# A change to a kernel

A Trainium2 kernel in raw Bass. Each change is traced through the code before it is run; then its result is given, and at the end why.

## The inputs

From the reference program:

~~~python
kernel_name = 'mk_adaln_attn_ffn_d2_seqx_r8_0fa919'
~~~

The reference program's inputs, by name, type and shape:

~~~text
x: float32 [16, 128, 128]
cond_8: float32 [16, 8]
L0_cond_skill_gate: float32 [8, 128, 512]
L0_cond_skill_up: float32 [8, 128, 512]
L0_cond_skill_down: float32 [8, 512, 128]
L0_cond_shared_gate: float32 [128, 512]
L0_cond_shared_up: float32 [128, 512]
L0_cond_shared_down: float32 [512, 128]
L0_attn_key_in: float32 [256, 4, 128]
L0_attn_value_in: float32 [256, 4, 128]
L0_attn_ln_g: float32 [128]
L0_attn_ln_b: float32 [128]
L0_attn_Wu: float32 [256, 128]
L0_attn_bu: float32 [256]
L0_attn_Wv: float32 [256, 128]
L0_attn_bv: float32 [256]
L0_attn_Wb: float32 [128, 128]
L0_attn_bb: float32 [128]
L0_attn_qqw: float32 [128]
L0_attn_qqb: float32 [128]
L0_attn_qkw: float32 [128]
L0_attn_qkb: float32 [128]
L0_attn_lqw: float32 [128]
L0_attn_lqb: float32 [128]
L0_attn_lkw: float32 [128]
L0_attn_lkb: float32 [128]
L0_attn_Wo: float32 [128, 256]
L0_attn_bo: float32 [128]
L0_attn_w_rel: float32 [127]
L0_cond2_W_base: float32 [128, 128]
L0_cond2_b_base: float32 [128]
L0_cond2_As: float32 [8, 16, 128]
L0_cond2_Bs: float32 [8, 128, 16]
L0_ffn_w_gate: float32 [384, 128]
L0_ffn_w_up: float32 [384, 128]
L0_ffn_w_down: float32 [128, 384]
L1_cond_weight: float32 [8, 128, 128]
L1_cond_mask: float32 [128, 128]
L1_cond_bias: float32 [128]
L1_attn_weight_q: float32 [128, 128]
L1_attn_weight_k: float32 [128, 128]
L1_attn_weight_v: float32 [128, 128]
L1_attn_theta: float32 [128]
L1_cond2_W_up: float32 [8, 256, 128]
L1_cond2_b_up: float32 [8, 256]
L1_cond2_W_gate: float32 [8, 256, 128]
L1_cond2_b_gate: float32 [8, 256]
L1_cond2_W_down: float32 [8, 128, 256]
L1_cond2_b_down: float32 [8, 128]
L1_ffn_sim_matrix: float32 [128, 16]
L1_ffn_gates: float32 [16]
L1_ffn_q_proj: float32 [16, 128, 128]
L1_ffn_k_proj: float32 [16, 128, 128]
L1_ffn_v_proj: float32 [16, 128, 128]
L1_ffn_o_proj: float32 [16, 128, 128]
~~~

## The kernel

This version passes the check below. Parts that the changes do not touch are left out, as marked.

~~~python
from contextlib import ExitStack
import numpy as np
import concourse.bass as bass
from concourse import mybir
F32 = mybir.dt.float32
F16 = mybir.dt.float16
BF16 = mybir.dt.bfloat16
I32 = mybir.dt.int32
I16 = mybir.dt.int16
U16 = mybir.dt.uint16
ALU = mybir.AluOpType
ACT = mybir.ActivationFunctionType
X_AX = mybir.AxisListType.X
NB, S, D = 16, 128, 128
# ... lines 15 to 39 left out
LANES = [
# ... lines 41 to 43 left out
    (("mean", 4), ("vvmm", 4), ("turn0", 1), ("turnw0", 1), ("qkvmm", 12)),
    (("varmm", 4), ("ppmm", 4), ("logits", 4), ("turnw", 3), ("scores", 4)),
# ... lines 46 to 48 left out
    (("ret_a", 1), ("fw_hi", 3), ("wbot", 8), ("l16", 4), ("sig_gates", 1), ("sigmoid", 4), ("sig_top", 2), ("gated16", 3), ("z", 4), ("x5", 4), ("qv_out", 8)),
    (("aw_hi", 1), ("xn_hi", 4), ("sig16", 5), ("vv", 4), ("sqr", 4), ("exp", 16)),
    (("route_exp", 2), ("theta", 1), ("q_sh", 4), ("sq", 4), ("rt_exp", 3), ("ptt", 4)),
    (("x_hi", 4), ("wt16", 1), ("wts0", 1), ("wts", 3), ("ot_hi", 3)),
    (("gated", 48), ("weff", 4), ("sin", 32), ("fw_lo", 3), ("k", 4), ("g", 8), ("x1", 4), ("l_max", 4), ("l_lo", 4),
     ("ff_max", 24), ("gate16", 4), ("gated_ff", 5), ("ot_ff", 4), ("o_lo", 12), ("x2", 4), ("pp", 4), ("w2", 2), ("weighed", 64), ("zw", 16)),
    (("xg", 4), ("kadd", 4), ("l_hi", 4), ("gated16_0", 1), ("o_max", 4), ("o_hi", 12), ("x4", 4), ("zlo", 64)),
    (("q", 4), ("sn", 1), ("part_max", 5), ("x3_lo", 4), ("rs", 4)),
    (("cent", 4), ("whole_max", 5), ("z_lo", 4), ("nm", 8)),
    (("const", 2), ("sh_lo", 2), ("sim_sq", 1), ("ffs", 4), ("k_out", 4)),
    (("x_lo", 4), ("xq", 4), ("quant", 12), ("ot_lo", 3)),
    (("route", 30), ("router", 114), ("rw", 3), ("done", 4)),
# ... lines 61 to 74 left out
    def wait_ge(self, name, value):
        of, begin = home(name)
        if self.met.get(of, 0) < begin + value:
            self.met[of] = begin + value
            self.e.wait_ge(self.by_home(of), begin + value)
# ... lines 80 to 82 left out
    def next(self):
        self.n += 1
        return self.sems(self.name)
def program(nc, A, out):
    with ExitStack() as ctx:
# ... lines 88 to 90 left out
        def S(name):
            of, begin = home(name)
            assert begin >= newest.get(of, 0), name
            newest[of] = begin
            raised[name] = raised.get(name, 0) + 1
            return by_home(of)
# ... lines 97 to 100 left out
        BK = [ctx.enter_context(nc.psum_tensor(f"bk{i}", [128, 512], F32)) for i in range(8)]
# ... lines 102 to 121 left out
        FW16 = sb("FW16", [128, 2, 9, 128], F16)
# ... lines 123 to 132 left out
        EIX = sb("EIX", [128, 2, 16], I32)
# ... lines 134 to 183 left out
                ex[6:6] = [("var", g - 1, 0)]
                ex[4:4] = [("mean", g - 1, 0)]
            if g == 3:
                ex[3:3] = [("rs", 1, 0)]
                ex[2:2] = [("rs", 0, 0)]
            order += ex
        NU = len(order)
        SPLITS = {1: (0,), 2: (1, 2), 3: (3,), 4: (4, 5), 5: (6,), 6: (7, 8), 7: (9,), 8: (10, 11), 9: (12,), 10: (13, 14), 11: (15,)}
        real = [k for k in range(NU) if order[k][0] in ("sh", "ex")]
        idx = {k: u for u, k in enumerate(real)}
        UNITS = len(real)
        SHARED, NS = 16, len(slots)
        FULL = 12
        def slot(u):
            n = u - SHARED
            i = n % NS
            return slots[i], f"gx{i}", n // NS + (2 if i < 8 - STAGES else 1 if i < STAGES else 0) + 1
        def spent(u):
            return ("down", u + 1) if u < FULL else ("h_lo", u - FULL + 1)
        def pair(k):
            return BK[2 * (k % 3)], BK[2 * (k % 3) + 1]
        def pair_free(k):
            kind, a, _ = order[k]
            return {"mean": ("cent", a + 1), "var": ("var", a + 1), "rs": ("xg", a + 1)}.get(kind) or ("gated", idx[k] + 1)
        ROOT = 12
        ROUTED, EXP_IN, WEIGHTS, BIASES = 13, 15, 24, 30
        PREP = {"bsc": 1, "kr": 2, "aw": 3, "th": 4, "sn": 5, "on3": 11, "bv": 14, "fq": 21}
        ROUTER, EXP_RT, LOGITS_RT = 38, 17, 12
        Q_AT, Q_STEPS = (0, 1, 2, 3, 0), (2, 4, 6, 9, 12)
        SMF = SM[:, :, :].rearrange("p a b -> p (a b)")
        LNS, SNS = SM[:, 34, :], SM[:, 35, :]
        SNT = sm(21)
        SIG = sm(22)
        BSW = big(4)
        _, U0, U1, BASE, _, QQ = (big(j) for j in range(6))
        XF = X16[:, :, :].rearrange("p a n -> p (a n)").bitcast(F32)
        QK = XF
        VT = WK[:, :, :].rearrange("p a n -> p (a n)").rearrange("p (t f) -> p t f", t=16)
        U = [U0, U1]
        xnv = [XH[:, h, :].rearrange("p (m t) -> p t m", t=16) for h in range(2)]
        qqv = QQ.rearrange("p (m t) -> p t m", t=16)
        qkv = QK.rearrange("p (m t) -> p t m", t=16)
        KT = BASE.rearrange("p (t n) -> p t n", t=16)
        PROJ = {"base": (512, "bb", BASE), "u0": (0, "bu0", U0), "u1": (128, "bu1", U1)}
        LT = XF
        MX = QS
        SLW = RQ[:, 4:5]
        U2 = RQ[:, 5:6]
        U3 = RQ[:, 6:7]
        P16 = RB[:, :].bitcast(F16).rearrange("p (h n) -> p h n", h=2)
        L16 = QT[:, 0:1024].bitcast(I16)
        LH = [WK[:, 0, 1024 * i:1024 * i + 1024].bitcast(F16) for i in range(2)]
        UP = [big(j) for j in range(3)]
        GT = [big(j) for j in range(3, 6)]
        G16 = [WK[:, 0, 0:1024].bitcast(I16), WK[:, 0, 1024:2048].bitcast(I16), WK[:, 1, 0:1024].bitcast(I16)]
        S16 = [WK[:, 1, 1024:2048].bitcast(U16), QT[:, 0:1024].bitcast(U16), QT[:, 1024:2048].bitcast(U16)]
        U16Q = [RC[:, 1024 * j:1024 * j + 1024].bitcast(I16) for j in range(3)]
        OH = [[UP[j][:, 1024 * i:1024 * i + 1024].bitcast(F16) for i in range(2)] for j in range(3)]
        pieces = [(0, slice(0, 1024)), (0, slice(1024, 2048)), (1, slice(0, 2048)), (2, slice(0, 2048))]
        GALL = WK[:, :, :].rearrange("p a n -> p (a n)")[:, 0:3072].bitcast(I16)
        FOLD = [GALL, PK0T[:, 0:1536].bitcast(I16), WEFF[:, 0:768].bitcast(I16), WEFF[:, 768:1152].bitcast(I16), WEFF[:, 1152:1344].bitcast(I16)]
        GTOP, STOP, S16TOP = QS[:, 36:37], QS[:, 37:38], QS[:, 38:39].bitcast(U16)[:, 0:1]
        pieces_s = [(0, slice(0, 1024)), (0, slice(1024, 2048)), (1, slice(0, 2048)), (2, slice(0, 1024)), (2, slice(1024, 2048))]
        def rq(i):
            return RQ[:, i:i + 1]
        C2W = [WEFF[:, CE * i:CE * i + CE] for i in range(2)] + [PK0T[:, CE * i:CE * i + CE] for i in range(2)]
        C2W += [STG[:, i // 2, CE * (i % 2):CE * (i % 2) + CE] for i in range(4)] + [RC[:, CE * i:CE * i + CE] for i in range(8)]
        X3H, Z3H = (big(i).bitcast(F16).rearrange("p (c h n) -> p c h n", c=4, h=2) for i in (0, 1))
        PT, VV = big(2), big(3)
        ATT16 = [AW16[:, 0, 256 + 128 * h:384 + 128 * h] for h in range(2)]
        WV16 = [AW16[:, h, 512:640] for h in range(2)]
        X5 = big(4)
        HALVED = (12, 13, 14, 15, 4, 5, 6, 7)
        GU = {b: (QT if b < 8 else RC)[:, 512 * (b % 4):512 * (b % 4) + 512] for b in HALVED}
        GU16 = {b: C2W[b][:, 0:512].bitcast(F16).rearrange("p (h n) -> p h n", h=2) for b in HALVED}
        X4H = {c: big(5)[:, 512 * c:512 * c + 512].bitcast(F16).rearrange("p (h n) -> p h n", h=2) for c in (1, 3)}
        SU = [WK[:, 0, 256 * i:256 * i + 256] for i in range(3)]
        HG = [WK[:, 1, 256 * i:256 * i + 256] for i in range(3)]
        XSQ = big(0)
# ... lines 263 to 269 stand in the diff
        wd = [nc.dram_tensor(f"expert_weights{c}", (16, 512), F32, kind="Internal") for c in range(4)]
        ID16 = AW16[:, 0, 0:128]
        W2 = AW16[:, 0, 128:256].rearrange("p (t e) -> p t e", e=32)
        WT16 = AW16[0:32, 1, 0:512]
        SEL = FW16[0:32, :, :, :].rearrange("p a k n -> p (a k n)")[:, 0:2048]
        def r16(i):
            o = 768 + 256 * (i % 5)
            return WK[:, i // 5, o:o + 256].rearrange("p (t e) -> p t e", e=16)
        RW = r16(6)
        QP, KP, VS = big(0), big(1), big(2)
        OT16 = big(3).bitcast(F16).rearrange("p (h n) -> p h n", h=2)
        ZB = big(5)
        zf = [ZB[:, 512 * i:512 * i + 512] for i in range(4)]
        ZH = X16[:, :, :].rearrange("p a (r n) -> p r a n", n=512)
        PP = WK[:, 0, :]
        PTT = X5
        NM, SS, RS = (sm(31 + i) for i in range(3))
        NI, LAG = 64, 3
        attention = {16 * c + LAG + 16 + d: (c, i) for c in range(3) for i, d in enumerate((0, 2, 4, 1))}
        attention[60] = (3, 3)
        plan = {}
        for c in range(3):
            for n in range(16):
                plan.setdefault(16 * c + LAG + 21 + n, []).append((c, n // 4, n % 4))
        STEPS = NI + LAG
        groups = [x for k in sorted(plan) for x in plan[k]]
        WO = WEFF[:, :]
        BK_T = (BK[0], BK[1], BK[2], BK[5])
# ... lines 298 to 304 stand in the diff
            return BK[(0, 1)[e1] if e1 < 2 else 6 + e1 % 2]
        def tensor(e):
            q = Eng(e, by_home)
            q.wait_ge("const", 1)
            for _ in range(14):
                e.matmul(BK[7][:, 0:128], ONES[:, :], ONES[:, :], start=True, stop=True)
            q.wait_ge("x_hi", 1)
            for _ in range(4):
                e.matmul(BK[7][:, 0:128], ONES[:, :], ONES[:, :], start=True, stop=True)
            def up(k):
                kind, a, j = order[k]
                u = idx[k]
                if k >= 3:
                    q.wait_ge(*pair_free(k - 3))
                if kind == "sh":
                    q.wait_ge("sh_lo", j // 2 + 1)
                    q.wait_ge("x_lo", a + 1)
                else:
                    w, sem, fills = slot(u)
                    w = w.bitcast(F16)
                    q.wait_ge(sem, 16 * fills)
                    q.wait_ge("x_lo", 4)
                for half, bank in enumerate(pair(k)):
                    if kind == "sh":
                        for n, (wp, xp) in enumerate(PASSES):
                            o = wp * 1536 + 384 * j + 128 * half
                            t = e.matmul(bank[:, :], W16[:, o:o + 128], X16[:, xp, cc(a)], start=(n == 0), stop=(n == 2))
                    else:
                        for jj in range(4):
                            for n, (wp, xp) in enumerate(PASSES):
                                o = 1536 * wp + 512 * half + 128 * jj
                                t = e.matmul(bank[:, bb_(jj)], w[:, o:o + 128], X16[:, xp, bb_(a)], start=(n == 0), stop=(n == 2))
                t.then_inc(S("up"), 1)
            def down(k):
# ... lines 339 to 341 left out
                bank = BK[6 + g % 2]
                if u < FULL:
# ... lines 344 to 347 left out
                    t = e.matmul(bank[:, :], SHW[:, o:o + 128], hf[u % 3], start=(j == 0), stop=(j == 3), skip_group_check=True)
                elif kind == "sh":
# ... lines 350 to 352 left out
                    for n, (wp, xp) in enumerate(PASSES):
                        o = wp * 1536 + 384 * j + 256
                        t = e.matmul(bank[:, :], W16[:, o:o + 128], H16[:, u % 3, xp, :], start=(j == 0 and n == 0), stop=(j == 3 and n == 2), skip_group_check=True)
                else:
# ... lines 357 to 360 left out
                    for jj in range(4):
                        for n, (wp, xp) in enumerate(PASSES):
                            o = 1536 * wp + 1024 + 128 * jj
                            t = e.matmul(bank[:, bb_(a % 4)], w[:, o:o + 128], H16[:, u % 3, xp, bb_(jj)], start=(j == 0 and jj == 0 and n == 0), stop=(j == 1 and jj == 3 and n == 2), skip_group_check=True)
                t.then_inc(S("down"), 1)
            def mean(c, bank):
                q.wait_ge("const", 2)
                q.wait_ge("q", c + 1)
                e.matmul(bank[:, :], ONESK[:, :], QT[:, cc(c)], start=True, stop=True).then_inc(S("mean"), 1)
            def var(c, bank):
                q.wait_ge("sq", c + 1)
                for i in range(4):
                    t = e.matmul(bank[:, i:i + 1], SQ[:, bb_(4 * c + i)], ONESK[:, 0:1], start=True, stop=True)
                if c == 2:
                    q.wait_ge("prep", PREP["sn"])
                    t = e.matmul(bank[:, 16:32], ONES[:, :], sm(20), start=True, stop=True)
                t.then_inc(S("varmm"), 1)
            def rstd(c, bank):
                q.wait_ge("diag", c + 1)
                e.matmul(bank[:, :], ONES[:, :], SQ[:, cc(c)], start=True, stop=True).then_inc(S("rstd"), 1)
# ... lines 381 to 494 left out
            for _ in range(11):
                e.matmul(BK[6][:, :], FW16[:, 0, 0, :], FW16[:, 0, 0:4, :], start=True, stop=True)
            for p in range(24):
# ... lines 498 to 504 left out
                for n, (wp, xp) in enumerate(PASSES):
                    t = e.matmul(BK[p % 7][:, :], FW16[:, wp, 3 * wi + j, :], LH[xp][:, cc(c)], start=(n == 0), stop=(n == 2))
# ... lines 507 to 510 left out
            for _ in range(8):
                e.matmul(BK[6][:, :], FW16[:, 0, 0, :], FW16[:, 0, 0:4, :], start=True, stop=True)
            quant_turn(4)
            for _ in range(6):
                e.matmul(BK[6][:, :], FW16[:, 0, 0, :], FW16[:, 0, 0:4, :], start=True, stop=True)
            for j in range(3):
                for c in range(4):
# ... lines 518 to 521 left out
                    for n, (wp, xp) in enumerate(PASSES):
                        t = e.matmul(BK[c][:, :], FW16[:, wp, 6 + j, :], OH[j][xp][:, cc(c)], start=(j == 0 and n == 0), stop=(j == 2 and n == 2))
# ... lines 524 to 531 left out
            def zmm(c):
                q.wait_ge("x3", c + 1)
                q.wait_ge("mix_lo", 2)
                q.wait_ge(*(("z_lo", c) if c else ("x2", 1)))
# ... lines 536 to 547 left out
            def ppmm(c):
                q.wait_ge("z_lo", c + 1)
                q.wait_ge(*(("pp", c) if c else ("x2", 3)))
# ... lines 551 to 554 left out
            def x4mm(c):
                q.wait_ge("vv", c + 1)
                q.wait_ge("pp", c + 1)
                q.wait_ge(*(("x4", c) if c else ("x2", 4)))
                for i in range(4):
                    t = e.matmul(BK[3][:, bb_(i)], VV[:, bb_(4 * c + i)], PT[:, bb_(4 * c + i)], start=True, stop=True)
                t.then_inc(S("x4mm"), 1)
            def mlp_up(b):
                if b in HALVED:
                    q.wait_ge("c2_lo", HALVED.index(b) + 1)
                    q.wait_ge("x4_lo", b // 8 + 1)
                else:
                    q.wait_ge(f"c2w{b}", 16)
                    q.wait_ge("x4", b // 4 + 1)
                q.wait_ge(*(("hid", 2 * (b - 1)) if b >= 2 else ("x3_lo", 3 + b)))
                for i in range(4):
                    if b in HALVED:
                        for n, (wp, xp) in enumerate(PASSES):
                            t = e.matmul(BK[6 + b % 2][:, bb_(i)], GU16[b][:, wp, bb_(i)], X4H[b // 4][:, xp, bb_(b % 4)], start=(n == 0), stop=(n == 2))
                    else:
                        t = e.matmul(BK[6 + b % 2][:, bb_(i)], C2W[b][:, bb_(i)], XT[:, bb_(b)], start=True, stop=True)
                t.then_inc(S("mlp_up"), 1)
            def mlp_down(b):
                q.wait_ge("hid", 2 * (b + 1))
                q.wait_ge(f"c2w{b}", 32 if b in HALVED else 16)
                if b % 4 == 0:
                    q.wait_ge(*(("x3_lo", 1 + b // 4) if b < 8 else ("x5", b // 4 - 1)))
                for i in range(2):
# ... lines 583 to 592 stand in the diff
                for t_ in range(4 * c, 4 * c + 4):
                    t = e.matmul(bank[:, 256 + t_:257 + t_], XSQ[:, bb_(t_)], ONES[:, 0:1], start=True, stop=True)
# ... lines 595 to 601 stand in the diff
            def spread_weights(e1):
                q.wait_ge("sel", 16)
                q.wait_ge("wt16", 1)
                q.wait_ge(*(("router", ROUTER) if e1 == 0 else ("wt16", 1) if e1 == 1 else ("hid", 32) if e1 < 4 else ("weighed", e1 - 1)))
                e.matmul(bank_w(e1)[:, :], SEL[:, bb_(e1)], WT16, start=True, stop=True).then_inc(S("spread"), 1)
            for job, n in ((x3mm, 0), (x3mm, 1), (x3mm, 2), (zmm, 0), (vvmm, 0), (x3mm, 3), (zmm, 1), (vvmm, 1), (ppmm, 0), (vvmm, 2), (zmm, 2),
                           (ppmm, 1), (x4mm, 0), (vvmm, 3), (zmm, 3), (ppmm, 2), (x4mm, 1), (mlp_up, 0), (ppmm, 3), (mlp_up, 1), (x4mm, 2),
                           (mlp_up, 2), (mlp_down, 0), (mlp_up, 3), (mlp_down, 1), (x4mm, 3)):
                job(n)
# ... lines 611 to 636 stand in the diff
                    for i, (wp, xp) in enumerate(SPLIT):
                        wo = (m * 16 + e1) * 128
                        t = e.matmul(BK[m][:, :], P16[:, wp, wo:wo + 128], ZH[:, n % 4, xp, :], start=(e1 == 0 and i == 0), stop=(e1 == 15 and i == 2))
                    if e1 == 15:
                        t.then_inc(S("qkvmm"), 1)
                if e1 == 0 and c:
                    q.wait_ge("qv_out", 2 * c)
                wo = (32 + e1) * 128
                for b in range(4):
                    for i, (wp, xp) in enumerate(SPLIT):
                        t = e.matmul(BK[2][:, bb_(b)], ZH[:, n % 4, xp, bb_(b)], P16[:, wp, wo:wo + 128], start=(e1 == 0 and b == 0 and i == 0), stop=(e1 == 15 and b == 3 and i == 2), skip_group_check=True)
                if e1 == 15:
                    t.then_inc(S("qkvmm"), 1)
                else:
                    t.then_inc(S("prod_q"), 1)
            def attend(c, i):
                if i == 0:
                    q.wait_ge("qv_out", 2 * c + 1)
                    q.wait_ge("k_out", c + 1)
                    q.wait_ge(*(("ot_lo", c) if c else ("wts", 1)))
                    for b in range(4):
                        t = e.matmul(BK[4][:, bb_(b)], QP[:, bb_(4 * c + b)], KP[:, bb_(4 * c + b)], start=True, stop=True)
                    t.then_inc(S("scores"), 1)
                elif i == 1:
                    q.wait_ge("turned", c + 1)
                    for b in range(4):
                        q.wait_ge("exp", 4 * c + (b + 1 if c == 3 else 4))
                        t = e.transpose(BK[5][:, bb_(b)], PP[:, bb_(4 * c + b)], pk1("ident"))
                    t.then_inc(S("pttmm"), 1)
                elif i == 2:
                    q.wait_ge("ptt", c + 1)
                    q.wait_ge("qv_out", 2 * c + 2)
                    for b in range(4):
                        t = e.matmul(BK[4][:, bb_(b)], VS[:, bb_(4 * c + b)], PTT[:, bb_(4 * c + b)], start=True, stop=True)
                    t.then_inc(S("otmm"), 1)
                else:
                    q.wait_ge(*((("ptt", c), ("wts", 3))[c == 0]))
                    for b in range(4):
                        t = e.transpose(BK[5][:, bb_(b)], XT[:, bb_(4 * c + b)], pk1("ident"))
                    t.then_inc(S("xtmm"), 1)
            def output(n):
                c, b, g = groups[n]
                q.wait_ge("ot_lo", c + 1)
                q.wait_ge(*(("acc", 4 * (n - 2)) if n >= 3 else ("wts", 3)))
                for i, (wp, xp) in enumerate(PASSES):
                    t = e.matmul(bank_o(n)[:, :], OT16[:, xp, bb_(4 * c + b)], P16[:, wp, 6144 + 512 * g:6656 + 512 * g], start=(i == 0), stop=(i == 2))
                t.then_inc(S("prod_o"), 1)
            n = 0
# ... lines 685 to 692 stand in the diff
                    product(k - LAG)
                if k in attention:
                    attend(*attention[k])
                for _ in plan.get(k, ()):
                    output(n)
                    n += 1
            attend(3, 0)
            output(43)
            output(44)
            attend(3, 1)
            output(45)
            attend(3, 2)
            def weighed_output(e1, b):
                q.wait_ge("zw", e1 + 1)
                q.wait_ge("wo", 16)
                if e1 == 0:
                    q.wait_ge(*(("qv_out", 8), ("k_out", 4), ("qv_out", 8), ("ptt", 4))[b])
                return e.matmul(BK_T[b][:, 0:128], ZW[e1][:, bb_(b)], WO[:, bb_(e1)], start=(e1 == 0), stop=(e1 == 15), skip_group_check=True)
            for e1 in range(12):
                for b in range(4):
                    weighed_output(e1, b)
                if e1 in (0, 4):
                    output(46 + (e1 == 4))
            for b in range(4):
# ... lines 717 to 719 left out
        def scalar(e):
# ... lines 721 to 725 left out
            def x_hi(c):
                q.wait_ge(("x0", "x1in", "x2in", "x3in")[c], 16)
                e.activation(X16[:, 0, cc(c)], XT[:, cc(c)], ACT.Copy).then_inc(S("x_hi"), 1)
            def sh_hi(h):
                q.wait_ge(f"sh{h}", 16)
                o = 768 * h
                e.activation(W16[:, o:o + 768], SHW[:, o:o + 768], ACT.Copy, scale=WS).then_inc(S("sh_hi"), 1)
            def expert_hi(i):
                x, o = i // 2, i % 2 * 768
                q.wait_ge(f"gx{x % STAGES}", 16 * (x // STAGES + 1))
                e.activation(RES16[:, x, 0, o:o + 768], slots[x % STAGES][:, o:o + 768], ACT.Copy, scale=WS).then_inc(S("expert_hi"), 1)
# ... lines 737 to 745 left out
            def diag(c):
                q.wait_ge("root", ROOT if c < 2 else 2 * ROOT)
                q.wait_ge("varmm", c + 1)
                for t_ in range(4 * c, 4 * c + 4):
                    t = e.activation(SQ[:, bb_(t_)], pk1("ident"), ACT.Copy, scale=LNS[:, t_:t_ + 1])
# ... lines 751 to 754 left out
            for k in range(NU + 3):
# ... lines 756 to 765 left out
                elif k < NU and order[k][0] == "mean":
# ... lines 767 to 769 left out
                if k - 1 in idx and idx[k - 1] >= FULL:
# ... lines 771 to 774 left out
                    e.activation(H16[:, u % 3, 0, :], hf[u % 3], ACT.Copy).then_inc(S("h_hi"), 1)
# ... lines 776 to 779 left out
                if k == 23:
                    q.wait_ge("pk0", 16)
                    e.activation(AW16[:, 0, :], PK0T[:, 0:640], ACT.Copy, scale=AS).then_inc(S("aw_hi"), 1)
                if k - 3 in idx and order[k - 3][0] == "sh" and order[k - 3][2] == 3:
                    g = order[k - 3][1]
                    q.wait_ge("down", idx[k - 3] + 1)
                    e.activation(QT[:, cc(g)], BK[6 + g % 2][:, :], ACT.Copy, scale=1.0 if g < FULL // 4 else 1.0 / WS).then_inc(S("q_sh"), 1)
# ... lines 787 to 789 left out
            def project(name, c):
                _, b, dst = PROJ[name]
# ... lines 792 to 807 left out
            e.activation(ATT[:, 2, :], BK[0][:, 0:128], ACT.Copy).then_inc(S("ret_a"), 1)
            def c2_hi(b):
                q.wait_ge(f"c2w{b}", 32)
                e.activation(GU[b], GU[b], ACT.Copy, scale=WS).then_inc(S("c2_ws"), 1)
                q.wait_ge("c2_ws", HALVED.index(b) + 1)
                e.activation(GU16[b][:, 0, :], GU[b], ACT.Copy).then_inc(S("c2_hi"), 1)
# ... lines 814 to 817 left out
            for i in range(3):
                q.wait_ge("fwt", i + 1)
                rows = BK[4 + i][:, 0:384].rearrange("p (k n) -> p k n", k=3)
                e.activation(FW16[:, 0, 3 * i:3 * i + 3, :], rows, ACT.Copy, scale=WS).then_inc(S("fw_hi"), 1)
            q.wait_ge("pk2", 16)
            for dst, src, scale in ((ATT16[0], ATT[:, 2, :], AWS), (WV16[0], pk2("Wv1"), WS)):
                q.wait_ge("ret_a", 1)
                e.activation(dst, src, ACT.Copy, scale=scale).then_inc(S("mix_hi"), 1)
            for b in range(12, 16):
                c2_hi(b)
            def wbot(o):
                q.wait_ge("wbotmm", o + 1)
                q.wait_ge("sin", 32)
                e.activation(WBOT[:, :].rearrange("p (b o j) -> p b o j", b=16, o=8)[:, :, o, :],
                             BK[o % 2][:, 0:256].rearrange("p (b j) -> p b j", b=16), ACT.Copy).then_inc(S("wbot"), 1)
# ... lines 833 to 852 left out
            for i, (j, h) in enumerate(pieces):
# ... lines 854 to 860 left out
                for jn, hn in (pieces_s[i:i + 1] if i < 3 else pieces_s[3:]):
                    e.activation(S16[jn][:, hn], GT[jn][:, hn], ACT.Copy, scale=65536.0).then_inc(S("sig16"), 1)
                if i == 3:
                    q.wait_ge("sig_top", 1)
                    e.activation(S16TOP, STOP, ACT.Copy, scale=65536.0).then_inc(S("sig_top"), 1)
# ... lines 866 to 879 left out
            def z(c):
                q.wait_ge("zmm", c + 1)
                e.activation(Z3H[:, c, 0, :], BK[0][:, :], ACT.Copy, scale=WS / AWS).then_inc(S("z"), 1)
            def vv(c):
                q.wait_ge("vvmm", c + 1)
                e.activation(VV[:, cc(c)], BK[1][:, :], ACT.Copy, scale=1.0 / WS).then_inc(S("vv"), 1)
            def su(b):
# ... lines 887 to 889 left out
                if b >= 3:
                    q.wait_ge("hid", 2 * (b - 2))
# ... lines 892 to 894 left out
            def x5(c):
                q.wait_ge("mlp_down", 4 * c + 4)
                for i in range(4):
                    b = 4 * c + i
                    t = e.activation(X5[:, bb_(b)], BK[4 + c % 2][:, bb_(i)], ACT.Identity, bias=BSEL[:, 4, b:b + 1], scale=1.0 / WS if b in HALVED else 1.0)
                t.then_inc(S("x5"), 1)
                q.wait_ge("x5", c + 1)
                q.wait_ge("x4mm", c + 1)
                e.activation(XSQ[:, cc(c)], X5[:, cc(c)], ACT.Square).then_inc(S("sqr"), 1)
            def router_exp(c0, c1):
                q.wait_ge("router", min(c0, 2) * ROUTER + EXP_RT)
                e.activation(RW[:, 4 * c0:4 * c1, :], RW[:, 4 * c0:4 * c1, :], ACT.Tanh, scale=0.5).then_inc(S("rt_exp"), 1)
            def z_hi(k):
                r = k % 4
                q.wait_ge("weighed", k + 1)
                q.wait_ge("p16", 8)
                if k >= 4:
                    c, e1 = (k - 4) // 16, (k - 4) % 16
                    q.wait_ge(*(("prod_q", 15 * c + e1 + 1) if e1 < 15 else ("qkvmm", 3 * c + 3)))
                e.activation(ZH[:, r, 0, :], zf[r], ACT.Copy).then_inc(S("z_hi"), 1)
            def x4_hi(c):
                q.wait_ge("x4", c + 1)
                e.activation(X4H[c][:, 0, :], XT[:, cc(c)], ACT.Copy).then_inc(S("x4_hi"), 1)
            for job, n in ((x3, 0), (x3, 1), (x3, 2), (z, 0), (vv, 0), (x3, 3), (z, 1), (vv, 1), (vv, 2), (z, 2), (vv, 3), (z, 3),
# ... lines 919 to 924 stand in the diff
                    x5((b - 5) // 4)
                if b == 9:
                    router_exp(0, 1)
                if b == 16:
# ... lines 929 to 936 stand in the diff
                q.wait_ge("nm", 2 * c + 2)
                q.wait_ge("router", 3 * ROUTER)
                for b in range(4 * c, 4 * c + 4):
                    e.activation(PP[:, bb_(b)], BK[4][:, bb_(b - 4 * c)], ACT.Exp, bias=NM[:, b:b + 1], scale=ISC,
                                 accum_out=SS[:, b:b + 1]).then_inc(S("exp"), 1)
            def ptt(c):
                q.wait_ge("pttmm", c + 1)
                e.activation(PTT[:, cc(c)], BK[5][:, :], ACT.Copy).then_inc(S("ptt"), 1)
            for k in range(STEPS):
                if k - 1 in attention and attention[k - 1][1] == 3:
                    c = attention[k - 1][0]
                    q.wait_ge("xtmm", c + 1)
# ... lines 949 to 957 stand in the diff
                    e.activation(WTS[c], BK_W[c][0:16, :], ACT.Copy).then_inc(S("wts"), 1)
                if k - 1 in attention:
                    c, i = attention[k - 1]
                    if i == 1:
                        ptt(c)
                    elif i == 2:
                        q.wait_ge("otmm", c + 1)
                        e.activation(OT16[:, 0, cc(c)], BK[4][:, :], ACT.Copy).then_inc(S("ot_hi"), 1)
                if k in attention and attention[k][1] == 0:
                    softmax(attention[k][0])
                if k >= LAG and k < NI + LAG and (k - LAG) % 16 == 15:
                    c = (k - LAG) // 16
                    q.wait_ge("qkvmm", 3 * c + 1)
                    e.activation(QP[:, cc(c)], BK[0][:, :], ACT.Copy).then_inc(S("qv_out"), 1)
                    q.wait_ge("qkvmm", 3 * c + 3)
                    e.activation(VS[:, cc(c)], BK[2][:, :], ACT.Copy).then_inc(S("qv_out"), 1)
            softmax(3)
            ptt(3)
        def vector(e):
            q = Eng(e, by_home)
            route, prep, root = Steps(S, "route"), Steps(S, "prep"), Steps(S, "root")
            tt, ts, stt, red = e.tensor_tensor, e.tensor_scalar, e.scalar_tensor_tensor, e.tensor_reduce
            def then(chain):
# ... lines 981 to 1075 left out
            def prep_fw(part):
# ... lines 1077 to 1083 left out
                elif part == 1:
                    then(prep)
                    tt(fw3, fw3, FR.unsqueeze(2).to_broadcast([128, 36, 32]), ALU.mult).then_inc(prep.next(), 1)
                elif part == 2:
# ... lines 1088 to 1120 left out
            def centred(c, bank):
                q.wait_ge("mean", c + 1)
                q.wait_ge("xq", c + 1)
                tt(QT[:, cc(c)], QT[:, cc(c)], bank[:, :], ALU.subtract).then_inc(S("cent"), 1)
            def variance(c, bank):
                q.wait_ge("varmm", c + 1)
                if c == 2:
                    e.tensor_copy(sm(15), bank[:, 16:32]).then_inc(S("sim_sq"), 1)
                ts(LNV[:, 4 * c:4 * c + 4], bank[:, 0:4], 1e-5, None, ALU.add).then_inc(S("var"), 1)
            def inverse_root(a, b):
# ... lines 1131 to 1136 left out
                for _ in range(3):
# ... lines 1138 to 1150 left out
            def xg(c, bank):
                q.wait_ge("rstd", c + 1)
                q.wait_ge("sq", c + 1)
                stt(QT[:, cc(c)], QT[:, cc(c)], col("ln_g"), bank[:, :], ALU.mult, ALU.mult).then_inc(S("xg"), 1)
# ... lines 1155 to 1159 left out
            for k in range(NU + 3):
                if k < NU:
# ... lines 1162 to 1164 left out
                    elif kind == "var":
# ... lines 1166 to 1169 left out
                    elif kind == "rs":
# ... lines 1171 to 1198 left out
                for _ in range(2):
                    next(ahead, None)
                for _ in range(6):
# ... lines 1202 to 1223 left out
            for _ in inverse_root(8, 32):
# ... lines 1225 to 1235 left out
            def fw_lo(i):
                q.wait_ge("fw_hi", i + 1)
                rows = BK[4 + i][:, 0:384].rearrange("p (k n) -> p k n", k=3)
                stt(FW16[:, 1, 3 * i:3 * i + 3, :], rows, WS, FW16[:, 0, 3 * i:3 * i + 3, :], ALU.mult, ALU.subtract).then_inc(S("fw_lo"), 1)
# ... lines 1240 to 1370 left out
                    q.wait_ge("o_hi", n)
                    tt(OH[j][1][:, cc(c)], G16[j][:, cc(c)], OH[j][0][:, cc(c)], ALU.subtract).then_inc(S("o_lo"), 1)
            for c in range(4):
                q.wait_ge("ffdown", 9 + c)
                q.wait_ge("ffs", 4)
                stt(XT[:, cc(c)], BK[c][:, :], SLW, XT[:, cc(c)], ALU.mult, ALU.add).then_inc(S("x2"), 1)
            def x3_lo(c):
                q.wait_ge("x3", c + 1)
                stt(X3H[:, c, 1, :], BK[4 + c][:, :], col("cbias"), X3H[:, c, 0, :], ALU.add, ALU.subtract).then_inc(S("x3_lo"), 1)
            def z_lo(c):
                q.wait_ge("z", c + 1)
                stt(Z3H[:, c, 1, :], BK[0][:, :], WS / AWS, Z3H[:, c, 0, :], ALU.mult, ALU.subtract).then_inc(S("z_lo"), 1)
            def pp(c):
                q.wait_ge("ppmm", c + 1)
                stt(four(PT[:, cc(c)]), four(BK[2][:, :]), 1.0 / WS, pk1("decT").unsqueeze(1).to_broadcast([128, 4, 128]), ALU.mult, ALU.mult).then_inc(S("pp"), 1)
            def x4(c):
                q.wait_ge("x4mm", c + 1)
                tt(XT[:, cc(c)], XT[:, cc(c)], BK[3][:, :], ALU.add).then_inc(S("x4"), 1)
            def hid(b):
                q.wait_ge("su", b + 1)
                if b >= 3:
                    q.wait_ge("mlp_down", b - 2)
                for i in range(2):
# ... lines 1394 to 1400 stand in the diff
                v = bank[:, 256 + 4 * c0:256 + 4 * c1]
                L, EQ, O1, L2, O2, HD, GA = (r16(i)[:, sl, :] for i in range(7))
                iota = iota16[:, sl, :]
                def b16(ap):
                    return ap.unsqueeze(2).to_broadcast([128, nt, 16])
                yield
                q.wait_ge("logits", c1)
                ts(sq, v, 1e-30, None, ALU.max).then_inc(rt.next(), 1)
                yield
                then(rt)
                ts(nr.bitcast(I32), sq.bitcast(I32), -0.5, 1597463007.0, ALU.mult, ALU.add).then_inc(rt.next(), 1)
                yield
                for _ in range(3):
                    then(rt)
                    tt(rm, nr, nr, ALU.mult).then_inc(rt.next(), 1)
                    yield
                    then(rt)
                    stt(rm, rm, -0.5, sq, ALU.mult, ALU.mult).then_inc(rt.next(), 1)
                    yield
                    then(rt)
                    stt(nr, rm, 1.5, nr, ALU.add, ALU.mult).then_inc(rt.next(), 1)
                    yield
                then(rt)
# ... lines 1424 to 1426 left out
                tt(L, bank[:, 64 * c0:64 * c1].rearrange("p (t e) -> p t e", e=16), b16(nr), ALU.mult).then_inc(rt.next(), 1)
# ... lines 1428 to 1473 left out
                q.wait_ge("rt_exp", c0 + 1)
# ... lines 1475 to 1482 left out
                then(rt)
                tt(GA, GA, HD, ALU.mult).then_inc(rt.next(), 1)
                yield
                then(rt)
                red(su1, GA, X_AX, ALU.add).then_inc(rt.next(), 1)
                yield
                then(rt)
                e.reciprocal(su1, su1).then_inc(rt.next(), 1)
                yield
                then(rt)
                tt(GA, GA, b16(su1), ALU.mult).then_inc(rt.next(), 1)
                assert rt.n == (c0 + 1) * ROUTER
                yield
            def x4_lo(c):
                q.wait_ge("x4_hi", c // 2 + 1)
                tt(X4H[c][:, 1, :], XT[:, cc(c)], X4H[c][:, 0, :], ALU.subtract).then_inc(S("x4_lo"), 1)
            for job, n in ((x3_lo, 0), (x3_lo, 1), (x3_lo, 2), (z_lo, 0), (x3_lo, 3), (z_lo, 1), (pp, 0), (z_lo, 2), (pp, 1), (x4, 0), (z_lo, 3),
                           (pp, 2), (x4, 1), (hid, 0), (x4_lo, 1), (pp, 3), (hid, 1), (x4, 2), (hid, 2), (hid, 3), (x4, 3), (x4_lo, 3)):
                job(n)
            def weights_in_halves():
                then(rt)
                w0 = RW[:, 0:4, :]
                ts(W2[:, :, 0:16], w0, 2048.0, None, ALU.mult).then_inc(S("w2"), 1)
# ... lines 1506 to 1524 stand in the diff
            def gather(n):
                c, b, g = groups[n]
                t_ = 4 * c + b
                q.wait_ge("prod_o", n + 1)
                q.wait_ge("turned", c + 1)
                q.wait_ge("rw", c + 1)
                for i in range(4):
                    e1 = 4 * g + i
                    if g or i:
                        q.wait_ge("acc", 4 * n + i)
                    stt(XT[:, bb_(t_)], bank_o(n)[:, bb_(i)], RW[:, t_, e1:e1 + 1], XT[:, bb_(t_)], ALU.mult, ALU.add).then_inc(S("acc"), 1)
            def negative_max(c):
                sl = slice(4 * c, 4 * c + 4)
                q.wait_ge("scores", c + 1)
                red(NM[:, sl], four(BK[4][:, :]), X_AX, ALU.max).then_inc(S("nm"), 1)
                q.wait_ge("nm", 2 * c + 1)
                ts(NM[:, sl], NM[:, sl], -ISC, None, ALU.mult).then_inc(S("nm"), 1)
            def inverse_sum(c):
                sl = slice(4 * c, 4 * c + 4)
                q.wait_ge("exp", 4 * c + 4)
                e.reciprocal(RS[:, sl], SS[:, sl]).then_inc(S("rs"), 1)
            n = 0
            others = router(2, 4)
            for k in range(STEPS):
                if k < NI:
                    c, e1 = k // 16, k % 16
                    if c == 0 and e1 < SPREADS:
                        q.wait_ge("spread", e1 + 1)
                    else:
                        again = c == 3 or c == 2 and e1 >= SPREADS
                        q.wait_ge(f"wr{8 * (c % 2) + e1 // 2}", 64 if again else 32)
                    q.wait_ge("x5", c + 1)
                    if k >= 4:
# ... lines 1558 to 1572 stand in the diff
                if k - 1 in attention and attention[k - 1][1] == 2:
                    c = attention[k - 1][0]
                    sl = slice(4 * c, 4 * c + 4)
                    q.wait_ge("ot_hi", c + 1)
                    tt(OT16[:, 1, cc(c)], BK[4][:, :], OT16[:, 0, cc(c)], ALU.subtract).then_inc(S("ot_lo"), 1)
                    inverse_sum(c)
                    q.wait_ge("rs", c + 1)
                    tt(RW[:, sl, :], RW[:, sl, :], RS[:, sl].unsqueeze(2).to_broadcast([128, 4, 16]), ALU.mult).then_inc(S("rw"), 1)
                if k >= LAG and k < NI + LAG and (k - LAG) % 16 == 15:
                    c = (k - LAG) // 16
                    q.wait_ge("qkvmm", 3 * c + 2)
                    e.tensor_copy(KP[:, cc(c)], BK[1][:, :]).then_inc(S("k_out"), 1)
                for _ in plan.get(k - 1, ()):
                    gather(n)
                    n += 1
            negative_max(3)
            gather(42)
            gather(43)
            inverse_sum(3)
            for e1 in range(16):
                q.wait_ge("otmm", 4)
                q.wait_ge("zlo", NI)
                q.wait_ge("qkvmm", 12)
                tt(ZW[e1], BK[4][:, :], WR[16 + e1], ALU.mult).then_inc(S("zw"), 1)
# ... lines 1597 to 1650 left out
        def sync(e):
# ... lines 1652 to 1672 left out
            for g in range(4):
                _, v = nc.values_load_multi_w_load_instructions(EIX[0:1, :, 4 * g:4 * g + 4], [mybir.EngineType.SP], min_val=0, max_val=7 * 128, skip_runtime_bounds_check_because="held in range above")
# ... lines 1675 to 1677 left out
            def fetch(u):
                n = u - SHARED
                to, sem, _ = slot(u)
                if n >= NS:
                    q.wait_ge("down", u - NS + 1)
                elif n >= STAGES:
# ... lines 1684 to 1720 left out
            def lay_out(c):
                q.wait_ge(*(("wts", c) if c else ("wts0", 1)))
# ... lines 1723 to 1831 left out
~~~

## The check

Each version is built for the chip and then run in the instruction-level simulator with its race detector on. The run must end, and the outputs must be finite and agree with the reference within bounds. A version can fail by a data race, a semaphore race, a deadlock, NaN or inf, wrong values, a read of memory that it has not written, or a refusal by the build. The simulator fills memory that was never written with NaN and refuses most reads of bytes that still belong to an earlier tile.

## Change 1, to the kernel above

~~~diff
--- before.py
+++ after.py
@@ -263,7 +263,7 @@
         NR, M1, J1, M2, J2, RM, IN, SU1 = (sm(23 + i) for i in range(8))
         iota16 = pk1("iota16").rearrange("p (t e) -> p t e", e=16)
         WTS = [RA[0:16, 6144:6656]] + [RA[0:16, 12288 + 512 * i:12800 + 512 * i] for i in range(3)]
-        BK_W = (BK[3], BK[4], BK[3], BK[5])
+        BK_W = (BK[2], BK[4], BK[3], BK[5])
         WR = [WEFF[:, 512 * i:512 * i + 512] for i in range(4)] + [QT[:, 512 * i:512 * i + 512] for i in range(4)]
         WR += [STG[:, i // 3, 512 * (i % 3):512 * (i % 3) + 512] for i in range(6)] + [PK0T[:, 512 * i:512 * i + 512] for i in range(3)]
         WR += [WBOT[:, 512 * i:512 * i + 512] for i in range(4)] + [RC[:, 512 * i:512 * i + 512] for i in range(12)]
@@ -298,7 +298,7 @@
         ZW = [ZB[:, 512 * i:512 * i + 512] for i in range(4)] + [QT[:, 512 * i:512 * i + 512] for i in range(4)]
         ZW += [STG[:, i // 3, 512 * (i % 3):512 * (i % 3) + 512] for i in range(6)] + [PK0T[:, 512 * i:512 * i + 512] for i in range(2)]
         SPREADS = 4
-        TURN, SEND = {7: (1,), 18: (2, 3)}, {8: (1,), 19: (2, 3)}
+        TURN, SEND = {9: (1,), 18: (2, 3)}, {10: (1,), 19: (2, 3)}
         def bank_o(n):
             return BK[(3, 6, 7)[n % 3]]
         def bank_w(e1):
@@ -583,10 +583,10 @@
                     t = e.matmul(BK[4 + (b // 4) % 2][:, bb_(b % 4)], C2W[b][:, 512 + 128 * i:640 + 128 * i], HG[b % 3][:, bb_(i)], start=(i == 0), stop=(i == 1))
                 t.then_inc(S("mlp_down"), 1)
             def logits(c):
-                bank = BK[(0, 2, 3, 3)[c]]
+                bank = BK[3 if c else 0]
                 q.wait_ge("x5", c + 1)
                 q.wait_ge("sn", 1)
-                q.wait_ge(*(("z_lo", 4), ("pp", 4), ("wts0", 1), ("wts0", 1))[c])
+                q.wait_ge(*(("z_lo", 4), ("x4", 4), ("router", ROUTER + LOGITS_RT), ("router", ROUTER + LOGITS_RT))[c])
                 for t_ in range(4 * c, 4 * c + 4):
                     e.matmul(bank[:, 16 * t_:16 * t_ + 16], X5[:, bb_(t_)], SNT, start=True, stop=True)
                 q.wait_ge("sqr", c + 1)
@@ -595,7 +595,7 @@
                 t.then_inc(S("logits"), 1)
             def turn_weights(c):
                 q.wait_ge("router", (ROUTER, 2 * ROUTER, 3 * ROUTER, 3 * ROUTER)[c])
-                q.wait_ge("x5" if c else "x4", 4)
+                q.wait_ge("x5" if c else "pp", 4)
                 for i in range(4):
                     t = e.transpose(BK_W[c][0:16, bb_(i)], RW[:, 4 * c + i, :], pk1("ident"))
                 t.then_inc(S("turnw" if c else "turnw0"), 1)
@@ -611,26 +611,29 @@
             for b in range(4, 18):
                 if b < 16:
                     mlp_up(b)
+                if b == 7:
+                    logits(0)
+                if b == 13:
+                    spread_weights(0)
+                    spread_weights(1)
                 mlp_down(b - 2)
-                if b in (7, 11, 16):
-                    logits(b // 4 - 1 if b < 16 else 2)
-                if b == 13:
+                if b == 12:
                     q.wait_ge("w2", 2)
                     q.wait_ge("vv", 4)
                     for i in range(4):
                         t = e.matmul(BK[1][0:32, bb_(i)], W2[:, i, :], ID16, start=True, stop=True)
                     t.then_inc(S("turn0"), 1)
+                if b == 13:
                     turn_weights(0)
-                if b == 15:
-                    spread_weights(0)
-                    spread_weights(1)
+                if b == 14:
+                    logits(1)
             def product(n):
                 c, e1 = n // 16, n % 16
                 q.wait_ge("zlo", n + 1)
                 q.wait_ge("p16", 8)
                 if n == 0:
                     q.wait_ge("weighed", 2)
-                    q.wait_ge("router", ROUTER + LOGITS_RT)
+                    q.wait_ge("wts0", 1)
                 for m in range(2):
                     if e1 == 0 and c:
                         q.wait_ge(*(("k_out", c) if m else ("qv_out", 2 * c - 1)))
@@ -685,8 +688,12 @@
             for k in range(STEPS):
                 if 2 <= k + 1 < SPREADS:
                     spread_weights(k + 1)
-                if k == 4:
-                    logits(3)
+                if k == 2:
+                    q.wait_ge("x5", 3)
+                    for _ in range(6):
+                        e.matmul(BK[4][:, :], FW16[:, 0, 0, :], FW16[:, 0, 0:4, :], start=True, stop=True)
+                if k in (5, 7):
+                    logits(2 if k == 5 else 3)
                 for c in TURN.get(k, ()):
                     turn_weights(c)
                 if LAG <= k < NI + LAG:
@@ -919,6 +926,9 @@
                            (su, 0), (x4_hi, 1), (su, 1), (su, 2), (su, 3), (x4_hi, 3), (su, 4)):
                 job(n)
             for b in range(5, 20):
+                if b == 13:
+                    q.wait_ge("turn0", 1)
+                    e.activation(WT16, BK[1][0:32, :], ACT.Copy).then_inc(S("wt16"), 1)
                 if b < 16:
                     su(b)
                 if b in (5, 9, 13, 17):
@@ -929,8 +939,6 @@
                     z_hi(0)
                     z_hi(1)
                 if b == 14:
-                    q.wait_ge("turn0", 1)
-                    e.activation(WT16, BK[1][0:32, :], ACT.Copy).then_inc(S("wt16"), 1)
                     q.wait_ge("turnw0", 1)
                     e.activation(WTS[0], BK_W[0][0:16, :], ACT.Copy).then_inc(S("wts0"), 1)
             def softmax(c):
@@ -949,9 +957,9 @@
                     e.activation(XT[:, cc(c)], BK[5][:, :], ACT.Copy).then_inc(S("turned"), 1)
                 if 2 <= k < NI:
                     z_hi(k)
-                if k == 2:
+                if k == 6:
                     router_exp(1, 2)
-                if k == 11:
+                if k == 14:
                     router_exp(2, 4)
                 for c in SEND.get(k, ()):
                     q.wait_ge("turnw", c)
@@ -1394,7 +1402,7 @@
                     stt(HG[b % 3][:, bb_(i)], BK[6 + b % 2][:, bb_(2 + i)], (BSELW[:, i, b:b + 1] if b in HALVED else BSEL[:, 2 + i, b:b + 1]), SU[b % 3][:, bb_(i)], ALU.add, ALU.mult).then_inc(S("hid"), 1)
             rt = Steps(S, "router")
             def router(c0, c1):
-                bank = BK[(0, 2, 3)[c0]]
+                bank = BK[3 if c0 else 0]
                 sl = slice(4 * c0, 4 * c1)
                 nt = 4 * (c1 - c0)
                 nr, m1, j1, m2, j2, rm, inn, su1, sq = (x[:, sl] for x in (NR, M1, J1, M2, J2, RM, IN, SU1, sm(35)))
@@ -1506,19 +1514,16 @@
                 q.wait_ge("w2", 1)
                 stt(W2[:, :, 16:32], w0, 2048.0, W2[:, :, 0:16], ALU.mult, ALU.subtract).then_inc(S("w2"), 1)
             first = router(0, 1)
-            for b in range(4, 15):
+            for b in range(4, 14):
                 hid(b)
-                if b >= 6:
+                if 5 <= b < 10:
                     for _ in range(7):
                         next(first, None)
-                if b == 12:
+                if b == 10:
                     for _ in first:
                         pass
                     weights_in_halves()
-                    second = router(1, 2)
-                if b > 12:
-                    for _ in range(8):
-                        next(second, None)
+            second = router(1, 2)
             def lower(n):
                 q.wait_ge("z_hi", n + 1)
                 tt(ZH[:, n % 4, 1, :], zf[n % 4], ZH[:, n % 4, 0, :], ALU.subtract).then_inc(S("zlo"), 1)
@@ -1558,15 +1563,15 @@
                         q.wait_ge("z_hi", k - 3)
                         q.wait_ge("zlo", k - 3)
                     tt(zf[k % 4], X5[:, cc(c)], bank_w(e1)[:, :] if c == 0 and e1 < SPREADS else WR[16 * (c % 2) + e1], ALU.mult).then_inc(S("weighed"), 1)
-                if k == 0:
-                    hid(15)
                 if 0 < k <= NI:
                     lower(k - 1)
-                if k < 6:
-                    for _ in range(4):
+                if k < 2:
+                    hid(14 + k)
+                elif k < 9:
+                    for _ in range(3 if k == 2 else 6):
                         next(second, None)
                 else:
-                    for _ in range(3 if k < 17 else 9):
+                    for _ in range(4 if k < 17 else 9):
                         next(others, None)
                 if k in attention and attention[k][1] == 0:
                     negative_max(attention[k][0])
~~~

### Trace

1. Inventory of the diff, in order.
 - `BK_W[0]`: BK[3] becomes BK[2].
 - `TURN`/`SEND`: 7/8 become 9/10.
 - `logits`: banks become BK0, then BK3 for c=1..3, with new waits.
 - `turn_weights(0)`: waits `pp` instead of `x4`.
 - Tensor MLP loop: `logits(0)` at b=7, `turn0` at 12, spreads and `turnw0` at 13, `logits(1)` at 14.
 - `product(0)`: waits `wts0`.
 - Tensor steps: six filler matmuls into BK4 at k=2, and `logits(2)`/`(3)` at k=5/7.
 - Scalar: `wt16` at b=13, `router_exp` at k=6 and 14.
 - Vector: router bank, pacing of `first`/`second`/`others`, and `hid(14)`/`hid(15)` at k=0/1.

2. BK2 through `turn_weights(0)`. Earlier users are `ppmm`, read by vector `pp`; `pp` 4 covers all four reads. The transposes raise `turnw0`, and scalar copies BK2 and raises `wts0`. The next writer is `product(0)`, now under `q.wait_ge("wts0", 1)`. The dropped `ROUTER + LOGITS_RT` wait guarded logits(1) in BK2, which has moved to BK3. The copy target `RA[0:16, 6144:6656]` appears to overlap VV=big(3). Its last tensor reads are x4mm, issued earlier on tensor, and scalar's `x4_hi(3)` waited `x4` 4, which follows `x4mm` 4. Ordered.

3. BK3. logits(1) waits `x4` 4, so all reads by `x4` are over. logits(2) and (3) write columns 128..255 and 264..271 after router 38+12=50, when router(1,2) has made its last printed bank read, `tt(L, ...)`. The arithmetic fits: sq 1, nr 2, nine Newton steps to 11, L as 12. The Trainium skill's PSUM page says two engines on one bank and quadrant collide even at disjoint columns; the 50 prevents that overlap. router(2,4) first waits `logits` 4. `turn_weights(2)` writes BK3 after router 114, and `output(0)` waits `wts` 3. Closed.

4. BK0 and BK1. logits(0) is in BK0 after `z_lo` 4. `spread_weights(0)` overwrites it after router 38. turn0 writes BK1 after `vv` 4; spread(1) waits `wt16` 1, the copy out of BK1. product(0) waits `weighed` 2, so both spreads have been read.

5. Fillers at k=2. BK4 held mlp_down(8..11), read by x5(2); `x5` 3 covers it. Operands are F16 from FW16, 128 by 512, the form of the earlier fillers; the SEL part arrived under `sel` 16, waited by the spreads. The next printed BK4 writer is `turn_weights(1)` on the same queue, and the TensorE page states matmuls complete in program order. No one reads the filler.

6. Does `first` deadlock? Vector at b=5 runs hid(5), and the second `next` waits `logits` 1. Tensor reaches logits(0) at b=7 after mlp_up(7), which waits hid 12: hid(0..5), met. logits(0) needs x5(0), which needs mlp_down(3) at tensor b=5. Clear. Seven steps per b give 35 by b=9; step 17 falls in b=7. Scalar's `router_exp(0,1)` at b=9 needs x5(1), hence mlp_down(7), hence hid 16: hid(7) precedes any possible `rt_exp` block. w2 after hid(10) then feeds turn0 at b=12, whose mlp_up(12) needs only hid 22.

7. Does b=13 close a loop? Scalar starts b=13 with `turn0`, issued at tensor b=12, then su(13). Tensor runs mlp_up(13) (hid 24), then spread(0) on `wt16`, already issued by scalar ahead of su(13). mlp_down(11) needs hid 24. No loop. `sel` is loaded in left-out lines, so whether that load sits behind `wts0` cannot be read.

8. hid(14)/hid(15) after the weighing. Vector k=0: spread 1, weighed(0), hid(14) on su 15; tensor's mlp_up(14) needs hid 26, mlp_up(15) hid 28, both already issued. k=1: weighed(1), `lower(0)` on z_hi 1, hid(15). Scalar does z_hi(0) after su(15) and before x5(3), and it needs `weighed` 1 and `p16` 8; the producer of `p16` is left out. z_hi(1) needs weighed 2, issued before lower(0). spread(2) waits hid 32. zf[1] and zf[3] overlap X4H[1] and X4H[3]; zf[1] comes after mlp_up(4..7), zf[3] at k=3 after hid(15), hence after mlp_up(15). Clean.

9. Pacing of `second`. Nexts: none at k=0,1; 3 at k=2; 6 each at k=3..8: 3+36=39. One initial yield plus one per step gives 1+38=39, so step 38 and its assert run at k=8, ahead of `others` at k=9. The hidden body prevents an exact yield count, but the old 40 is compatible and the printed pattern is one yield per step. Step 12 is next 13, at k=4, so logits(2) at tensor k=5 is served.

10. Could the vector block on `rt_exp` before scalar can act? Scalar k=6 does z_hi(6), needing weighed 7 from vector k=6. By the end of vector k=5 there are 21 nexts. The old schedule had 24 by the end of k=1 with `router_exp` at scalar k=2 behind weighed 3, and it ended; so the `rt_exp` wait lies at next 25 or later. 21 < 25 is safe. Step 17 (next 18) is at k=5, so 55 is reachable. z_hi(6) also needs prod_q 3, from product(2) at tensor k=5, after logits(2).

11. `others`: 4 each at k=9..16 gives 32, then 9 at k=17, so 41 ≥ 39. Step 17 is at k=13; end of k=13 is 20 nexts, below 25; scalar acts at k=14. turnw(1) at tensor k=9 needs 76, met at vector k=8. turnw(2,3) at k=18 needs 114, met at k=17.

12. Shared lanes. S asserts lane order. Printed lanes: turn0 before turnw0 before qkvmm; logits (to k=7) before turnw (k=9) before scores (k=19); wt16, wts0, wts, ot_hi; pp, w2, weighed; rt_exp before ptt. All hold. The lane of `spread` is left out; spread(0) now precedes mlp_up(14), which would matter only if those shared one.

13. Forecast: every printed bank reuse and engine cycle closes. The riskiest new access is BK2 as the transpose target, closed by `pp` 4 and `wts0` 1. Residual doubt sits in hidden lanes, `p16`, `sel` and the exact yield count. The version is expected to pass.

Verdict before the run: it passes the check (chance of passing: 80 in 100).

### Result

The version failed with a data race.

~~~text
PsumBankConflict: PSUM bank conflict (core 0): PE WRITE(bk3) and the earlier DVE READ(bk3) both use PSUM bank 3, partitions 0-31, and nothing orders them: the earlier instruction is DVE instruction #503 and engine PE is only synchronized with DVE instructions through #502.
Prior Instruction I-2758 : DVE TensorTensor wait:S[route]>=80 out=[dt.float32@WK_set+832:[[4096, 128], [1, 64]]] in=[dt.float32@bk3_set+64:[[512, 128], [1, 64]], dt.float32@SM_set+372:[[640, 128], [1, 4], [0, 16]]] op=AluOpType.mult  update:S[route]++1
Current Instruction I-6005 :  PE Matmult wait:S[route]>=80 out=[dt.float32@bk3_set+128:[[512, 128], [1, 16]]] in=[dt.float32@SM_set+336:[[640, 128], [1, 16]], dt.float32@RA_set+9216:[[13824, 128], [1, 128]]] start_tensor_calc=True stop_tensor_calc=True tile_size=(128, 128) tile_position=(0, 0) 
~~~

## Trying a fix

The message has `logits(2)` on the PE, writing `bk3` from column 128, start at `route` 80, while the DVE read by `tt(L, ...)` at column 64 also waits for 80 and raises 81. The `route` lane holds 30 counts before `router`, so 80 is router 38 + 12 = 50, the count that starts L. L raises 51: `sq` 1, `nr` 2, Newton steps to 11, likely one left-out step as 12, L as 13. Step 3 counted L as 12. The change set this off by moving logits(1) to BK3 with `ROUTER + LOGITS_RT` as guard for logits(2) and (3). Both need L's completion. Adding 1 in their shared wait supplies it. The constant stays, since left-out lines may use it. The other printed use, in `product`, is gone already.

~~~diff
--- before.py
+++ after.py
@@ -587,5 +587,5 @@
                 q.wait_ge("x5", c + 1)
                 q.wait_ge("sn", 1)
-                q.wait_ge(*(("z_lo", 4), ("x4", 4), ("router", ROUTER + LOGITS_RT), ("router", ROUTER + LOGITS_RT))[c])
+                q.wait_ge(*(("z_lo", 4), ("x4", 4), ("router", ROUTER + LOGITS_RT + 1), ("router", ROUTER + LOGITS_RT + 1))[c])
                 for t_ in range(4 * c, 4 * c + 4):
                     e.matmul(bank[:, 16 * t_:16 * t_ + 16], X5[:, bb_(t_)], SNT, start=True, stop=True)
~~~

The PE now waits for `route` 81, which only L's completion raises, so the read of BK3 precedes both later writes. With one yield per step, step 13 is next 14, reached at vector k=4, before that engine needs anything from `logits(2)` at tensor k=5, so no deadlock is expected. The risks are a later bank read in left-out router lines and a second fault hidden behind this one. Chance of passing: 84 in 100.

The patched version passed the check.

The run confirms that L's own count closes the BK3 race and that no second fault was hidden behind it in the simulator; the patched version was not run on a chip. The patch cures the fault: both `logits(2)` and `logits(3)` follow the read. It gives up only the unsafe overlap with that read, and no other printed place needs mending. Which operation fills count 12 stays a guess at left-out lines.

## Why change 1 failed

The rule is the Trainium skill's PSUM page: TensorE writes and VectorE reads in one bank and quadrant collide even at disjoint columns, returning wrong data. On the chip the fault shows only when the two accesses overlap in time (not run).

In the passing kernel the same 12 stood before `product(0)` on BK[2]. `zlo` 1 protected it: 20 nexts of `second` precede `lower(0)`, and L is next 14.

The trace in hindsight. The forecast was wrong. Step 3 reached the right pair, bank and hazard, then closed it with "nine Newton steps to 11, L as 12". It fitted the count to the constant 12.

The printed layout says otherwise. After the Newton loop stand `then(rt)`, three left-out lines, and then `tt(L, ...)`. The steps around it each take an operation, a `yield` and a `then(rt)`, which is exactly three lines after a `then(rt)`. That leaves room for one more increment, which the message's counts confirm.

Step 2 took the dropped `ROUTER + LOGITS_RT` wait as the guard of BK2. It was one short there too, and another wait gave the order. A later user that lacks such a wait, like `logits(2)`, exposes the constant.

Step 9's "Step 12 is next 13, at k=4" is right for step 12, but the bank read is next 14, in the same k. The totals of 39 and 41 nexts recount correctly. Step 13 is false where it says that every printed bank reuse closes. It doubted the yield count, but not the place of L on which the 50 rested.

To carry over. When a change makes an existing step-count constant the only guard of a PSUM bank, recount that the awaited value is raised by the last reader itself or by something ordered after its completion, and check which other wait had been covering it before.
